# A change to a kernel

A Trainium2 kernel in raw Bass. Each change is traced through the code before it is run; then its result is given, and at the end why.

## The inputs

From the reference program:

~~~python
kernel_name = 'mk_flamingo_gated_d1_seqx_r4_4e9aef'
~~~

The reference program's inputs, by name, type and shape:

~~~text
x: float32 [8, 256, 256]
ctx_1024: float32 [8, 256, 256]
g_xattn: float32 [1]
g_ffn: float32 [1]
L0_xattn_Wq: float32 [256, 256]
L0_xattn_bq: float32 [256]
L0_xattn_Wk: float32 [256, 256]
L0_xattn_bk: float32 [256]
L0_xattn_Wv: float32 [256, 256]
L0_xattn_bv: float32 [256]
L0_xattn_Wo: float32 [256, 256]
L0_xattn_bo: float32 [256]
L0_ffn_cn_w1: float32 [256, 256]
L0_ffn_cn_b1: float32 [256]
L0_ffn_cn_w2: float32 [256, 128]
L0_ffn_cn_b2: float32 [128]
L0_ffn_cn_w3: float32 [128, 64]
L0_ffn_cn_b3: float32 [64]
L0_ffn_cn_w4: float32 [64, 1]
L0_ffn_cn_b4: float32 [1]
L0_ffn_gc_w1: float32 [256, 128]
L0_ffn_gc_b1: float32 [128]
L0_ffn_gc_w2: float32 [128, 64]
L0_ffn_gc_b2: float32 [64]
L0_ffn_gc_w3: float32 [64, 1]
L0_ffn_gc_b3: float32 [1]
L0_ffn_adaptive_range: float32 [1]
~~~

## The kernel

This version passes the check below. Parts that the changes do not touch are left out, as marked.

~~~python
import concourse.bass as bass
from concourse import mybir
from contextlib import ExitStack
FP32 = mybir.dt.float32
F32R = mybir.dt.float32r
ALU = mybir.AluOpType
ACT = mybir.ActivationFunctionType
AX = mybir.AxisListType
P = 128
B, S, D = 8, 256, 256
H = 16
DK = D // H
C = D // P
TC = S // P
HC = H // C
G = H // 4
# ... lines 17 to 25 stand in the diff
UNITS = CYCLES * PAIRS
TP = 2 * TC
N2 = 2 * S
EPS = 1e-5
STAGES = "ABCDE"
LAST = B + 1
TAIL = B + 2
class At:
    def __init__(self, base):
        self.base, self.u, self.ring = base, base % 2, base % RING
    def n(self):
        return self.base
    def back(self, n):
        return At(self.base - n)
    def count(self, per, more):
# ... lines 41 to 48 stand in the diff
    def batch(self, stage):
        lag = STAGES.index(stage)
        if not 0 <= self.base - lag < B:
            return None
        return At(self.base - lag)
def run_steps(step):
    for s in range(1, LAST + 1):
        step(Step(s))
def build(nc, x, ctx_in, g_xattn, g_ffn, wq, bq, wk, bk, wv, bv, wo, bo,
          w1, b1, w2, b2, w3, b3, w4, b4, gw1, gb1, gw2, gb2, gw3, gb3, arange, out):
    with ExitStack() as stack:
        def sb(name, shape, dt=FP32):
            return stack.enter_context(nc.sbuf_tensor(name, shape, dt))
        def sem(name):
            return stack.enter_context(nc.semaphore(name))
        stacks_at = -(-nc.sbuf_base // 32) * 32
        sb("stacks", [P, 2 * RING, HC, S])
        place = lambda name, i, shape, dt: nc.alloc_sbuf_tensor_at(name, shape, dt, offset=stacks_at + i * HC * S * 4)
        q_st = [place(f"q_st{u}", 2 * u, [P, HC, S], F32R) for u in range(RING)]
        k_st = [place(f"k_st{u}", 2 * u + 1, [P, HC, S], F32R) for u in range(RING)]
        xr = place("xr", 0, [P, B, TC, D], FP32)
        mixed = place("mixed", 2, [P, PAIRS, TP, D], FP32)
        tw = place("tw", 4, [P, B, TC, D], FP32)
        uv_2 = sb("uv_2", [P, TP, 2 * D])
        ident = sb("ident", [P, P])
        ones = sb("ones", [P, P])
        zeros = sb("zeros", [2, HC, S])
# ... lines 76 to 82 left out
        w4_col = sb("w4_col", [P, 2])
# ... lines 84 to 105 left out
        x_t = sb("x_t", [P, C, S])
# ... lines 107 to 110 left out
        ct_hi, ct_lo = (sb(f"ct_{part}", [P, 2, C, S], F32R) for part in ("hi", "lo"))
        q_hi = sb("q_hi", [P, 2, C, S], F32R)
        q_lo = sb("q_lo", [P, 2, C, S], F32R)
        k_hi = sb("k_hi", [P, 2, C, S], F32R)
        k_lo = sb("k_lo", [P, 2, C, S], F32R)
# ... lines 116 to 119 left out
        probs = sb("probs", [P, 2, 4, S])
        o_t = sb("o_t", [P, 2, G, S])
# ... lines 122 to 124 left out
        o_nt = sb("o_nt", [P, C, S])
# ... lines 126 to 134 left out
        uv_0 = sb("uv_0", [P, TP, 2 * D])
# ... lines 136 to 139 left out
        uv = [[uv_0[:, k, :] for k in range(TP)],
              [c_in[:, 0, :, :].rearrange("p t d -> p (t d)"), c_in[:, 1, :, :].rearrange("p t d -> p (t d)"),
               xn[:, :, :].rearrange("p t d -> p (t d)"), o_t[:, 0, 0:2, :].rearrange("p g s -> p (g s)")],
              [uv_2[:, k, :] for k in range(TP)],
              [x_in[:, k, :, :].rearrange("p t d -> p (t d)") for k in range(TP)]]
        x_parts = [[t[:, c, :, :] for c in range(C)] for t in (q_hi, q_lo, k_hi, k_lo)]
        x_hi, x_lo = x_parts[0::2], x_parts[1::2]
        tz = sb("tz", [P, UNITS, 2, TC])
        coup = sb("coup", [P, UNITS, 2, TC])
# ... lines 149 to 164 left out
        bank = [stack.enter_context(nc.psum_tensor(f"bank{i}", [P, 512], FP32)) for i in range(8)]
        st_bank, s1_bank, pv_bank, misc = bank[0:2], bank[2:4], bank[4], bank[5:8]
        l1_bank, uv_bank, l2_bank, gl_bank, l3_bank, l4_bank = bank[0:2], bank[2:4], bank[4], bank[5], bank[6], bank[7]
        names = """ident_done half_neg_done params_in gates_in small_in bias_in w_tp_ready w_t_copied tanh_done
            prep_done gates_ready w4_zeroed ones_done v_zeroed v_ones aggr_done rstd_added rstd_done xn_done
            c_tp_ready ct_hi_done x_tp_ready x_t_copied
            k_ready k_hi_done k_lo_done q_ready q_hi_done q_lo_done v_ready v_done
            s1_ready s1_maxed max_hi_done max_parts_done max_tp_ready max_t_copied
            st_ready exp_done pv_done o_t_copied o_tp_ready rden_done o_normed o_nt_ready o_nt_copied
            xb_done y_ready x2_done aggr2_done rstd2_added rstd2_done x2n_done x2_tp_ready state_ready
            l1_ready g1_done l2_ready g2_done l3_ready g3_done l4_ready tanh_z_done coup_done
# ... lines 176 to 182 stand in the diff
        weight_in = [sem(f"weight_in{i}") for i in range(4)]
        k_ones = [sem(f"k_ones{u}") for u in range(RING)]
        q_zeroed = [sem(f"q_zeroed{u}") for u in range(RING)]
        zeros_done = sem("zeros_done")
        stored = sem("stored")
        (ident_done, half_neg_done, params_in, gates_in, small_in, bias_in, w_tp_ready, w_t_copied, tanh_done,
         prep_done, gates_ready, w4_zeroed, ones_done, v_zeroed, v_ones, aggr_done, rstd_added, rstd_done, xn_done,
         c_tp_ready, ct_hi_done, x_tp_ready, x_t_copied,
         k_ready, k_hi_done, k_lo_done, q_ready, q_hi_done, q_lo_done, v_ready, v_done,
         s1_ready, s1_maxed, max_hi_done, max_parts_done, max_tp_ready, max_t_copied,
# ... lines 193 to 196 left out
         fin_done, signs_done, w_lo_done, ct_lo_done, bv_repeated, wo_bv_ready, wo_bv_added, out_scaled, coefficients_done, w1_split) = [sem_of[n] for n in names]
# ... lines 198 to 205 left out
        def free_bank(pe, st, use):
# ... lines 207 to 209 left out
            for back in range(1, 3 * len(order)):
                name, stage, signal, per, more = order[(i - back) % len(order)]
                at = Step(st.base + (i - back) // len(order)).batch(stage)
                if at is not None:
                    pe.wait_ge(signal, at.count(per, more))
                    break
# ... lines 216 to 221 stand in the diff
        def weight_columns(part, w):
            return part[:, w // 2, :, :].rearrange("p c n -> p (c n)")
        W_ORDER = (1, 0, 2, 3)
        block = stack.enter_context(nc.Block())
        @block.sync
# ... lines 227 to 233 stand in the diff
                             ctx_in[at.n(), :, :].rearrange("(t p) d -> p t d", p=P)).then_inc(c_loaded[at.u], 16)
            def stack_part(at, stack, i, part, o):
                sp.dma_start(stack[at.ring][i:P:PARTS, o * HC // 2:(o + 1) * HC // 2, :].bitcast(FP32),
                             part[:, at.u, o, :].bitcast(FP32)).then_inc(stacked[at.ring][o], 16)
            def stack_queries(at, blocks):
                if 0 in blocks:
                    if at.base < RING:
# ... lines 241 to 248 stand in the diff
                    stack_part(at, q_st, 2, q_hi, o)
                sp.wait_ge(q_lo_done, at.count(2, 2))
                for o in blocks:
                    stack_part(at, q_st, 1, q_lo, o)
            def stack_keys(at, blocks):
                if at.base < RING:
                    sp.wait_ge(k_ones[at.ring], 1)
                sp.wait_ge(k_hi_done, at.count(2, 2))
                for o in blocks:
                    stack_part(at, k_st, 0, k_hi, o)
                    stack_part(at, k_st, 1, k_hi, o)
                sp.wait_ge(k_lo_done, at.count(2, 2))
                for o in blocks:
                    stack_part(at, k_st, 2, k_lo, o)
            def store_max(at, half):
                sp.wait_ge(max_t_copied, at.count(2, half + 1))
                for i in range(2):
                    sp.dma_start(q_st[at.ring][MAX_ROWS[i]:P:GROUP_ROWS, half * (HC // 2):(half + 1) * (HC // 2), :].bitcast(FP32),
                                 max_t[half][i * HC * TC:(i + 1) * HC * TC, :].bitcast(FP32)).then_inc(max_stored[half], 16)
            load(At(0))
            for i, bias in enumerate((bq, bk)):
                for c in range(C):
                    sp.dma_start(bqk[:, i, c:c + 1], bias.rearrange("(o h c r a) -> o c r h a", o=C, c=C, r=DK, a=1)[c],
                                 allow_slow_non_contiguous=True).then_inc(bias_in, 16)
            for c in range(C):
                sp.dma_start(bv_col[:, c:c + 1], bv[c * P:(c + 1) * P].rearrange("(p a) -> p a", a=1),
                             allow_slow_non_contiguous=True).then_inc(bias_in, 16)
            load(At(1))
            for w, i in ((wv, 2), (wo, 3)):
                sp.dma_start(w_raw[:, i, :, :], w.rearrange("(c p) i -> p c i", p=P)).then_inc(weight_in[i], 16)
            def load_params():
                sp.dma_start(w1_sb[:, :, :], w1.rearrange("(c p) i -> p c i", p=P)).then_inc(params_in, 16)
                sp.dma_start(w2_sb[:, :, :], w2.rearrange("(c p) i -> p c i", p=P)).then_inc(params_in, 16)
# ... lines 282 to 293 stand in the diff
                if c:
                    store_max(c, 1)
                if a:
                    if a.base + 2 < B:
                        load(At(a.base + 2))
                    stack_queries(a, range(C))
# ... lines 300 to 305 stand in the diff
                sp.dma_start(out[b, :, :].rearrange("(t p) d -> p t d", p=P), x2[:, b, :, :]).then_inc(stored, 16)
            sp.wait_ge(stored, 16 * B)
        @block.gpsimd
        def _(pool):
            nc.gpsimd.memset(ident[:, :], 0.0).then_inc(ident_done, 1)
            pool.wait_ge(ident_done, 1)
            nc.gpsimd.affine_select(out=ident[:, :], in_=ident[:, :], compare_op=ALU.not_equal, fill=1.0,
                                    base=0, pattern=[[-1, P]], channel_multiplier=1).then_inc(ident_done, 1)
# ... lines 314 to 335 stand in the diff
                            (scal[:, 1:2], g_ffn.partition_broadcast(P)),
                            (scal[:, 2:3], arange.partition_broadcast(P)),
                            (scal[:, 3:4], b4.partition_broadcast(P)),
                            (scal[:, 4:5], gb3.partition_broadcast(P))), gates_in)
            def load_ffn():
                load_small(((b1_sb[:, 0:1], b1[0:P].rearrange("(p a) -> p a", a=1)),
# ... lines 342 to 348 left out
                            (w4_col[0:64, 0:1], w4),
                            (w4_col[64:P, 1:2], w4)), small_in)
# ... lines 351 to 355 left out
            def input_scale(a):
                if a.base >= 1:
                    pool.wait_ge(xn_done, a.count(1, 0))
                scale_of(mean_var, aggr_done, var_eps, rstd[:, :], a, rstd_added, rstd_done)
            def normalize_input(a):
                pool.wait_ge(rstd_done, a.count(1, 1))
                pool.wait_ge(x_tp_ready, a.count(1, 0))
                for t in range(TC):
                    last = nc.gpsimd.tensor_scalar(xn[:, t, :], x_in[:, a.n(), t, :], mean_var[:, t, 0:1], rstd[:, t:t + 1],
                                                   ALU.subtract, ALU.mult)
                last.then_inc(xn_done, 1)
# ... lines 367 to 394 left out
            def step(st):
# ... lines 396 to 398 left out
                if st.base == LAST:
                    pool.wait_ge(st_ready, 16 * (B - 1))
                    unfold(0)
                if st.base + 1 < B:
                    n = At(st.base + 1)
                    input_scale(n)
                    normalize_input(n)
# ... lines 406 to 408 left out
                if st.base == 1:
                    load_gates()
# ... lines 411 to 418 stand in the diff
            unfold(1)
            output_scale(last)
# ... lines 421 to 423 left out
        def _(pe):
            pe.wait_ge(ident_done, 2)
            def transpose_weight(i, psum):
                w = W_ORDER[i]
                pe.wait_ge(weight_in[w], 16 * C if w < 2 else 16)
                for ci in range(C):
                    for co in range(C):
                        last = nc.tensor.transpose(psum[:, ci * D + co * P:ci * D + (co + 1) * P],
                                                   w_raw[:, w, co, ci * P:(ci + 1) * P], ident[:, :])
                last.then_inc(w_tp_ready, 1)
            def transposes(psum, src, ready):
                for c in range(C):
                    for t in range(TC):
                        last = nc.tensor.transpose(psum[:, c * S + t * P:c * S + (t + 1) * P],
                                                   src[:, t, c * P:(c + 1) * P], ident[:, :])
                last.then_inc(ready, 1)
            def product(psum, pairs):
                for i, (lhs_t, rhs) in enumerate(pairs):
                    last = nc.tensor.matmul(psum, lhs_t, rhs, start=(i == 0), stop=(i == len(pairs) - 1))
# ... lines 443 to 448 left out
            def project(psum, pairs, ready):
                for co in range(C):
                    last = product(psum[:, co * S:(co + 1) * S], [(w[:, co * P:(co + 1) * P], src) for src, w in pairs])
                last.then_inc(ready, 1)
            def project_row(psum, pairs, ready, t):
                product(psum[:, t * D:(t + 1) * D], [(src[:, t * P:(t + 1) * P], w) for src, w in pairs]).then_inc(ready, 1)
            def project_rows(psum, pairs, ready):
                for t in range(TC):
# ... lines 457 to 464 stand in the diff
                g, t = j // 2, j % 2
                rows = slice(e * GROUP_ROWS, (e + 1) * GROUP_ROWS)
                return nc.tensor.matmul(st_bank[e][:, i * S:(i + 1) * S],
# ... lines 468 to 481 stand in the diff
                    for n in range(2):
                        max_bank_free(b, j, n)
# ... lines 484 to 488 left out
                elif b:
# ... lines 490 to 495 left out
                elif c:
# ... lines 497 to 502 left out
            def times_values(c, j):
# ... lines 504 to 509 left out
                for i in range(4):
                    last = nc.tensor.matmul(pv_bank[SLOT * i:SLOT * (i + 1), g % 2 * S:(g % 2 + 1) * S],
# ... lines 512 to 514 left out
            def transpose_max(st, at, half, use):
                pe.wait_ge(max_parts_done, at.count(2, half + 1))
                psum = free_bank(pe, st, use)
                if use == "max0" and at.base == B - 1:
                    pe.wait_ge(v_done, B - 1)
                    psum = max_bank(at, use)
                nc.tensor.transpose(psum[0:2 * HC * TC, 0:P],
                                    max_parts[:, half, :, :, :, :].bitcast(FP32).rearrange("p a c h t -> p (a c h t)"),
                                    ident[:, :]).then_inc(max_tp_ready, 1)
            def transpose_outputs(st, d, half):
                pe.wait_ge(o_t_copied, d.count(2, half + 1))
                psum = free_bank(pe, st, "o_a" if half == 0 else "o_b")
                for t in range(TC):
                    for i in range(2):
                        last = nc.tensor.transpose(psum[:, (2 * t + i) * P:(2 * t + i + 1) * P],
                                                   o_t[:, d.u, 2 * half + i, t * P:(t + 1) * P], ident[:, :])
                last.then_inc(o_tp_ready, 1)
            def products(p, k):
                n = TP * p + k
                if k == 0:
                    pe.wait_ge(x_parts_done, 2 * (p + 1))
                if n == 0:
                    pe.wait_ge(w1_split, 8)
                    pe.wait_ge(max_t_copied, 2 * (B - 2) + 2)
                elif n < TP:
                    pe.wait_ge(uv_done, n)
                elif n == TP:
                    pe.wait_ge(s1_maxed, 16 * B)
                elif n >= TP + 2:
                    pe.wait_ge(uv_done, n - 1)
                i = 0
                for x_part, w_part in ((x_hi, uv_hi), (x_hi, uv_lo), (x_lo, uv_hi)):
                    for ci in range(C):
                        last = nc.tensor.matmul(uv_psum(n)[:, :], x_part[p % 2][ci][:, k // TC, k % TC * P:(k % TC + 1) * P],
                                                w_part[:, ci, :], start=(i == 0), stop=(i == 3 * C - 1))
                        i += 1
                last.then_inc(uv_ready, 1)
            def layer1(n):
                p = n % PAIRS
                if n < PAIRS:
                    pe.wait_ge(uv_done, TP * (p + 1))
                    src = lambda k: uv[p][k]
                else:
                    pe.wait_ge(mixed_done, n - PAIRS + 1)
                    src = lambda k: mixed[:, p, k, :]
                if n == 0:
                    pe.wait_ge(exp_done, 16 * B)
                if n >= 1:
                    pe.wait_ge(g1_done, 2 * n)
                for co in range(C):
                    for k in range(TP):
                        last = nc.tensor.transpose(l1_bank[co][:, k * P:(k + 1) * P], src(k)[:, co * P:(co + 1) * P],
                                                   ident[:, :])
                    last.then_inc(l1_ready, 1)
            def layer2(n):
                pe.wait_ge(g1_done, 2 * n + 2)
                if n >= 1:
                    pe.wait_ge(g2_done, n)
                for ci in range(C):
                    last = nc.tensor.matmul(l2_bank[:, :], w2_sb[:, ci, :], h1[n % 2][:, ci, :],
                                            start=(ci == 0), stop=(ci == C - 1))
                last.then_inc(l2_ready, 1)
            def layer3(n):
                pe.wait_ge(g2_done, n + 1)
                if n >= 1:
                    pe.wait_ge(g3_done, n)
                for half in range(2):
                    last = nc.tensor.matmul(l3_bank[64 * half:64 * (half + 1), 0:S], w3_sb[:, :],
                                            h2[n % 2][:, half * S:(half + 1) * S], start=True, stop=True)
                last.then_inc(l3_ready, 1)
            def layer4(n):
                pe.wait_ge(g3_done, n + 1)
                if n == 0:
                    pe.wait_ge(state_ready, 2 * (B - 1))
                if n >= 1:
                    pe.wait_ge(tanh_z_done, n)
                for t in range(TC):
                    last = nc.tensor.matmul(l4_bank[:, 2 * t:2 * t + 2], h3[n % 2][:, t * P:(t + 1) * P], w4_col[:, :],
                                            start=True, stop=True)
                last.then_inc(l4_ready, 1)
            def output_bias():
                pe.wait_ge(bv_repeated, C)
                pe.wait_ge(w_t_copied, 4)
                product(misc[0][:, 0:D], [(x2n[:, ci, 0:P], wqo[:, 1, ci, :]) for ci in range(C)]
                        ).then_inc(wo_bv_ready, 1)
            def transpose_context(st, a):
                pe.wait_ge(c_loaded[a.u], a.count_of_parity(16))
                transposes(free_bank(pe, st, "c_t"), c_in[:, a.u, :, :], c_tp_ready)
# ... lines 603 to 611 left out
            def project_v(st, b, t):
                if b.base == 0:
                    pe.wait_ge(w_t_copied, 4)
                    pe.wait_ge(w_lo_done, 2)
                if b.base == B - 1:
                    pe.wait_ge(max_t_copied, b.count(2, 1))
                psum = free_bank(pe, st, "v") if t == 0 else misc[bank_of("v")]
                project_row(psum, times_kv((ct_hi[:, b.u, :, :], ct_lo[:, b.u, :, :]), 1), v_ready, t)
# ... lines 620 to 625 left out
            def transpose_state(st, e):
                pe.wait_ge(x2n_done, e.count(1, 1))
                if e.base == B - 4:
                    pe.wait_ge(uv_done, TP)
                transposes(free_bank(pe, st, "x2_t"), x2n, x2_tp_ready)
            def step(st):
                a, b, c, d, e = (st.batch(x) for x in STAGES)
                a = a if st.base >= 2 else None
                for j in range(8):
# ... lines 635 to 648 left out
                    if j == 1:
# ... lines 650 to 653 left out
                        if st.base == LAST:
# ... lines 655 to 669 left out
                    if j == 6:
                        if e and st.base < LAST:
                            transpose_state(st, e)
                        if b:
# ... lines 674 to 687 stand in the diff
            project_k(Step(0), At(0))
            transpose_x(Step(1), At(1))
            transpose_weight(2, weight_bank[2])
            transpose_weight(3, weight_bank[3])
            transpose_context(Step(1), At(1))
            project_q(Step(1), At(1))
            project_k(Step(1), At(1))
            run_steps(step)
            tail, last = Step(TAIL), At(B - 1)
            times_values(last, 7)
# ... lines 698 to 720 stand in the diff
                                       start=(ci == 0), stop=(ci == C - 1))
            ins.then_inc(gl_ready, 1)
            products(3, 0)
            pe.wait_ge(gl_done, 1)
            nc.tensor.matmul(gl_bank[0:64, 64:64 + B], gw2_sb[:, :], gh1[:, :], start=True, stop=True).then_inc(gl_ready, 1)
            products(3, 1)
            pe.wait_ge(gl_done, 2)
# ... lines 728 to 744 stand in the diff
                for c in range(C):
                    act.dma_start(w_raw[:, i, c, :], w.rearrange("(o h c r) i -> o c r h i", o=C, c=C, r=DK)[c]).then_inc(weight_in[i], 16)
            def copy_weight(i, psum):
                w = W_ORDER[i]
                act.wait_ge(w_tp_ready, i + 1)
                nc.scalar.copy(weight_columns(wkv_hi if w in (1, 2) else wqo, w), psum[:, :]).then_inc(w_t_copied, 1)
            def split_hi(p):
                act.wait_ge(state_ready, 2 * (2 * p + 2))
# ... lines 753 to 759 stand in the diff
                    nc.scalar.copy(x_hi[p % 2][ci], state[:, 2 * p:2 * p + 2, ci, :]).then_inc(x_hi_done, 1)
            def copy_uv(p, k):
                act.wait_ge(uv_ready, TP * p + k + 1)
                nc.scalar.copy(uv[p][k], uv_psum(TP * p + k)[:, :]).then_inc(uv_done, 1)
            def project_hi(at, i, dst, ready, done, psum):
# ... lines 765 to 767 left out
                for c in range(C):
                    nc.scalar.activation(dst[:, at.u, c, :], psum[:, c * S:(c + 1) * S], ACT.Identity,
                                         bias=bqk[:, i, c:c + 1]).then_inc(done, 1)
            def gelu1(n):
                for co in range(C):
                    act.wait_ge(l1_ready, 2 * n + co + 1)
                    if co == 0 and n >= 2:
                        act.wait_ge(l2_ready, n - 1)
                    nc.scalar.activation(h1[n % 2][:, co, :], l1_bank[co][:, :], ACT.Gelu,
                                         bias=b1_sb[:, co:co + 1]).then_inc(g1_done, 1)
            def gelu2(n):
                act.wait_ge(l2_ready, n + 1)
                if n >= 2:
                    act.wait_ge(l3_ready, n - 1)
                nc.scalar.activation(h2[n % 2], l2_bank[:, :], ACT.Gelu, bias=b2_sb[:, :]).then_inc(g2_done, 1)
            def gelu3(n):
                act.wait_ge(l3_ready, n + 1)
                if n >= 2:
                    act.wait_ge(l4_ready, n - 1)
                nc.scalar.activation(h3[n % 2], l3_bank[:, 0:S], ACT.Gelu, bias=b3_sb[:, :]).then_inc(g3_done, 1)
# ... lines 788 to 794 left out
            def tanh_z(n):
                act.wait_ge(l4_ready, n + 1)
                nc.scalar.activation(tz[:, n, :, :].rearrange("p h t -> p t h"),
                                     l4_bank[:, 0:2 * TC].rearrange("p (t h) -> p t h", h=2), ACT.Tanh,
                                     bias=half_b[:, 0:1], scale=0.5).then_inc(tanh_z_done, 1)
            def copy_context(a):
                act.wait_ge(c_tp_ready, a.count(1, 1))
                nc.scalar.copy(ct_hi[:, a.u, :, :].rearrange("p c s -> p (c s)"), misc[bank_of("c_t")][:, :]).then_inc(ct_hi_done, 1)
            def copy_x_t(a):
                act.wait_ge(x_tp_ready, a.count(1, 1))
                nc.scalar.copy(x_t[:, :, :].rearrange("p c s -> p (c s)"), misc[bank_of("x_t")][:, :]).then_inc(x_t_copied, 1)
            def split_q(a):
                project_hi(a, 0, q_hi, q_ready, q_hi_done, misc[bank_of("q")])
            def split_k(a):
                project_hi(a, 1, k_hi, k_ready, k_hi_done, misc[bank_of("k")])
# ... lines 810 to 817 left out
            def copy_normed(d):
                act.wait_ge(o_nt_ready, d.count(1, 1))
                nc.scalar.copy(o_nt[:, :, :].rearrange("p c s -> p (c s)"), misc[bank_of("o_nt")][:, :]).then_inc(o_nt_copied, 1)
            def copy_values(b):
# ... lines 822 to 824 left out
                nc.scalar.copy(v_sl[:, b.u, :, :, 0:DK], misc[bank_of("v")][:, :].rearrange("p (t h e) -> p t h e", t=TC, e=DK)
                               ).then_inc(v_done, 1)
            def copy_state(e, psum):
                act.wait_ge(x2_tp_ready, e.count(1, 1))
                for ci in range(C):
                    nc.scalar.activation(state[:, e.n(), ci, :], psum[:, ci * S:(ci + 1) * S], ACT.Identity,
                                         accum_out=sums[:, ci, e.n():e.n() + 1]).then_inc(state_ready, 1)
            def step(st):
                a, b, c, d, e = (st.batch(x) for x in STAGES)
                a = a if st.base >= 2 else None
                for j in range(8):
                    if c:
                        for i in range(2):
# ... lines 838 to 841 left out
                            nc.scalar.activation(probs[:, j % 2, 2 * e_row:2 * e_row + 2, :].rearrange("p i s -> p (i s)"),
                                                 st_bank[e_row][:, :], ACT.Exp, scale=DK ** -0.5).then_inc(exp_done, 1)
                    if j == 0:
                        if d:
                            copy_outputs(d, 1)
                        if a:
                            copy_context(a)
                        if c:
                            copy_max(c, 1, "max1")
                    if j == 1:
                        if a:
                            copy_x_t(a)
                        if st.base == LAST:
                            copy_state(e, misc[bank_of("x2_t")])
# ... lines 856 to 869 left out
                    if j == 7 and e and st.base < LAST:
                        copy_state(e, misc[bank_of("x2_t")])
                    if st.base == B:
                        if j == 1:
# ... lines 874 to 893 stand in the diff
            copy_weight(2, weight_bank[2])
            copy_weight(3, weight_bank[3])
            copy_context(At(1))
# ... lines 897 to 899 left out
            last = At(B - 1)
            copy_outputs(last, 1)
# ... lines 902 to 921 stand in the diff
            act.wait_ge(gl_ready, 2)
            nc.scalar.activation(gh2[:, :], gl_bank[0:64, 64:64 + B], ACT.Gelu, bias=gb2_sb[:, :]).then_inc(gl_done, 1)
            copy_uv(3, 1)
            act.wait_ge(gl_ready, 3)
# ... lines 926 to 946 stand in the diff
            for b in range(2 * (PAIRS - 2), B - 1):
                scale_residual(b)
        @block.vector
        def _(dve):
            nc.vector.memset(ones[:, :], 1.0).then_inc(ones_done, 1)
            nc.vector.memset(k_st[0][:, :, :].bitcast(FP32), 1.0).then_inc(k_ones[0], 1)
            def low_part(dst, psum, hi, hi_done, count, done):
                dve.wait_ge(hi_done, count)
                nc.vector.tensor_tensor(dst, psum, hi.bitcast(FP32), ALU.subtract).then_inc(done, 1)
            def weight_lo(i):
                w = W_ORDER[i]
                low_part(weight_columns(wkv_lo, w), weight_bank[i][:, :], weight_columns(wkv_hi, w), w_t_copied, i + 1, w_lo_done)
# ... lines 959 to 964 left out
            def prepare_gates():
                dve.wait_ge(wo_bv_ready, 1)
                dve.wait_ge(gates_in, 16 * 6)
                nc.vector.tensor_tensor(bo_bc[:, :], bo_bc[:, :], misc[0][:, 0:D], ALU.add).then_inc(wo_bv_added, 1)
# ... lines 969 to 996 left out
                                                   ).then_inc(w1_split, 1)
            def max_of(b, j):
# ... lines 999 to 1005 stand in the diff
                    dve.wait_ge(max_tp_ready, at.count(2, half - 1))
                nm = neg_max[:, half, :, :, :].rearrange("p c h t -> p c (h t)")
                hi, lo = (max_parts[:, half, i, :, :, :].rearrange("p c h t -> p c (h t)") for i in range(2))
                dve.wait_ge(s1_maxed, at.count(16, 8 * (half + 1)))
                nc.vector.tensor_copy(hi, nm)
# ... lines 1011 to 1017 stand in the diff
                    dve.wait_ge(xn_done, n.count(1, 0))
                dve.drain()
                for t in range(TC):
                    nc.vector.bn_aggr(mean_var[:, t, :], stats[:, t, :]).then_inc(aggr_done, 1)
            def residual_sum(d):
                dve.wait_ge(y_ready, d.count(1, 1))
                dve.wait_ge(xb_done, d.count(2, 2))
                nc.vector.scalar_tensor_tensor(x2[:, d.n(), :, :].rearrange("p t d -> p (t d)"),
                                               misc[0][:, :], tanh_g[:, 0:1], x_b[:, :, :].rearrange("p t d -> p (t d)"),
# ... lines 1027 to 1034 left out
            def project_lo(at, i, hi, lo, hi_done, done, psum):
                dve.wait_ge(hi_done, at.count(2, 2))
                for c in range(C):
                    nc.vector.scalar_tensor_tensor(lo[:, at.u, c, :], psum[:, c * S:(c + 1) * S], bqk[:, i, c:c + 1],
                                                   hi[:, at.u, c, :].bitcast(FP32), ALU.add, ALU.subtract).then_inc(done, 1)
            def norm_outputs(d, half):
                dve.wait_ge(o_tp_ready, d.count(2, half + 1))
                src = misc[bank_of("o_a")][:, :].rearrange("p (t h e) -> p t h e", t=TC, e=SLOT)
# ... lines 1043 to 1055 left out
            def split_context(a):
                low_part(flat(ct_lo[:, a.u, :, :]), misc[bank_of("c_t")][:, :], flat(ct_hi[:, a.u, :, :]), ct_hi_done, a.count(1, 1), ct_lo_done)
            def normalize_input(a):
                dve.wait_ge(rstd_done, a.count(1, 1))
                if a.base >= 1:
                    dve.wait_ge(x_tp_ready, a.count(1, 0))
                for t in range(TC):
                    last = nc.vector.tensor_scalar(xn[:, t, :], x_in[:, a.n(), t, :], mean_var[:, t, 0:1], rstd[:, t:t + 1],
                                                   ALU.subtract, ALU.mult)
                last.then_inc(xn_done, 1)
            def low_q(a):
                project_lo(a, 0, q_hi, q_lo, q_hi_done, q_lo_done, misc[bank_of("q")])
            def low_k(a):
                project_lo(a, 1, k_hi, k_lo, k_hi_done, k_lo_done, misc[bank_of("k")])
            def step(st):
                a, b, c, d, e = (st.batch(x) for x in STAGES)
                a = a if st.base >= 2 else None
                for j in range(8):
# ... lines 1074 to 1076 left out
                        split_max(b, 0)
                    if b:
# ... lines 1079 to 1090 stand in the diff
                    if j == 4 and a:
                        low_k(a)
# ... lines 1093 to 1097 left out
                        prepare_signs()
                    if st.base == 2:
# ... lines 1100 to 1126 stand in the diff
            norm_outputs(last, 1)
            residual_sum(last)
# ... lines 1129 to 1159 left out
            def turn_v(p):
                for k in range(TP):
                    nc.vector.scalar_tensor_tensor(v_of(p, k), u_of(p, k), column(minus_c1[:, p, :, :], k), v_of(p, k),
                                                   ALU.mult, ALU.add)
            for n in range(UNITS):
# ... lines 1165 to 1170 left out
                if cycle < CYCLES - 1:
                    for k in range(TP):
# ... lines 1173 to 1208 left out
def kernel(**inputs):
# ... lines 1210 to 1219 left out
    args.append(nc.dram_tensor("out_0_dram", (B, S, D), _mybir.dt.float32, kind="ExternalOutput").ap())
# ... lines 1221 to 1223 left out
~~~

## The check

Each version is built for the chip and then run in the instruction-level simulator with its race detector on. The run must end, and the outputs must be finite and agree with the reference within bounds. A version can fail by a data race, a semaphore race, a deadlock, NaN or inf, wrong values, a read of memory that it has not written, or a refusal by the build. The simulator fills memory that was never written with NaN and refuses most reads of bytes that still belong to an earlier tile.

## Change 1, to the kernel above

~~~diff
--- before.py
+++ after.py
@@ -17,9 +17,10 @@
 SLOT = 32
 GROUP_ROWS = 64
 PARTS = 4
+WARM = 18
 MAX_ROWS = (GROUP_ROWS - 5, GROUP_ROWS - 1)
 RING = 3
-STACKED = (16 * 7, 16 * 6)
+STACKED = 16 * 6
 MAX_STORED = 16 * C
 CYCLES = 3
 PAIRS = B // 2
@@ -41,8 +42,9 @@
         return per * self.base + more
     def count_of_parity(self, per):
         return per * (self.base // 2 + 1)
-    def count_of_ring(self, per):
-        return per * (self.base // RING + 1)
+    def count_stacked(self, o):
+        uses = self.base // RING
+        return STACKED * (uses + 1) + (16 * uses if o == 0 else 0)
 class Step:
     def __init__(self, base):
         self.base = base
@@ -176,7 +178,7 @@
             x_hi_done x_parts_done uv_ready uv_done mixed_done xr_done tw_done gl_ready gl_done base_done fin_done signs_done
             w_lo_done ct_lo_done bv_repeated wo_bv_ready wo_bv_added out_scaled coefficients_done w1_split""".split()
         sem_of = {n: sem(n) for n in names}
-        x_loaded = [sem(f"x_loaded{u}") for u in range(2)]
+        x_loaded = [sem(f"x_loaded{n}") for n in range(B)]
         c_loaded = [sem(f"c_loaded{u}") for u in range(2)]
         stacked = [[sem(f"stacked{u}{o}") for o in range(C)] for u in range(RING)]
         max_stored = [sem(f"max_stored{half}") for half in range(2)]
@@ -216,6 +218,8 @@
             return misc[m]
         def max_bank(at, use):
             return misc[1] if use == "max0" and at.base == B - 1 else misc[bank_of(use)]
+        def max_psum(b, j, i):
+            return st_bank[i] if b.base == 0 and j % 2 else s1_bank[i]
         def uv_psum(n):
             return misc[2] if n < TP else uv_bank[n % 2]
         weight_bank = [pv_bank, misc[0], st_bank[0], st_bank[1]]
@@ -227,7 +231,7 @@
         def _(sp):
             def load(at):
                 sp.dma_start(x_in[:, at.n(), :, :],
-                             x[at.n(), :, :].rearrange("(t p) d -> p t d", p=P)).then_inc(x_loaded[at.u], 16)
+                             x[at.n(), :, :].rearrange("(t p) d -> p t d", p=P)).then_inc(x_loaded[at.base], 16)
                 if at.base >= 2:
                     sp.wait_ge(c_tp_ready, at.back(2).count(1, 1))
                 sp.dma_start(c_in[:, at.u, :, :],
@@ -241,8 +245,8 @@
                         sp.wait_ge(q_zeroed[at.ring], 1)
                     else:
                         sp.wait_ge(st_ready, at.back(RING).count(16, 16))
-                    sp.wait_ge(zeros_done, 1)
-                    sp.dma_start(q_st[at.ring][MAX_ROWS[0]:P:GROUP_ROWS, :, :].bitcast(FP32), zeros[:, :, :]).then_inc(stacked[at.ring][0], 16)
+                        sp.wait_ge(zeros_done, 1)
+                        sp.dma_start(q_st[at.ring][MAX_ROWS[0]:P:GROUP_ROWS, :, :].bitcast(FP32), zeros[:, :, :]).then_inc(stacked[at.ring][0], 16)
                 sp.wait_ge(q_hi_done, at.count(2, 2))
                 for o in blocks:
                     stack_part(at, q_st, 0, q_hi, o)
@@ -282,12 +286,12 @@
                 sp.dma_start(w3_sb[:, :], w3).then_inc(params_in, 16)
                 sp.dma_start(gw1_sb[:, :, :], gw1.rearrange("(c p) i -> p c i", p=P)).then_inc(params_in, 16)
                 sp.dma_start(gw2_sb[:, :], gw2).then_inc(params_in, 16)
+            load(At(2))
             for n in range(2):
                 for o in range(C):
                     stack_queries(At(n), (o,))
                     stack_keys(At(n), (o,))
-                load(At(n + 2))
-            load_params()
+            load(At(3))
             def step(st):
                 a, b, c = st.batch("A"), st.batch("B"), st.batch("C")
                 a = a if st.base >= 2 else None
@@ -300,6 +304,8 @@
                     stack_keys(a, range(C))
                 if b:
                     store_max(b, 0)
+                if st.base == 1:
+                    load_params()
             run_steps(step)
             for i, b in enumerate((*range(B - 2), B - 1, B - 2)):
                 sp.wait_ge(fin_done, TC * (i + 1))
@@ -314,22 +320,22 @@
             nc.gpsimd.memset(half_neg[:, :], -0.5).then_inc(half_neg_done, 1)
             nc.gpsimd.memset(eps[:, :], EPS).then_inc(half_neg_done, 1)
             pool.wait_ge(half_neg_done, 2)
-            nc.gpsimd.memset(zeros[:, :, :], 0.0).then_inc(zeros_done, 1)
-            nc.gpsimd.memset(q_st[1][:, :, :].bitcast(FP32), 0.0).then_inc(q_zeroed[1], 1)
+            nc.gpsimd.memset(q_st[0][:, :, :].bitcast(FP32), 0.0).then_inc(q_zeroed[0], 1)
             def load_small(pairs, done):
                 for dst, src in pairs:
                     pool.dma_start(dst, src, allow_slow_non_contiguous=True).then_inc(done, 16)
             def zero_rest():
-                pool.wait_ge(rstd_done, 1)
+                nc.gpsimd.memset(q_st[1][:, :, :].bitcast(FP32), 0.0).then_inc(q_zeroed[1], 1)
                 nc.gpsimd.memset(k_st[1][:, :, :].bitcast(FP32), 1.0).then_inc(k_ones[1], 1)
-                nc.gpsimd.memset(q_st[2][:, :, :].bitcast(FP32), 0.0).then_inc(q_zeroed[2], 1)
-                nc.gpsimd.memset(k_st[2][:, :, :].bitcast(FP32), 1.0).then_inc(k_ones[2], 1)
-                nc.gpsimd.memset(w4_col[:, :], 0.0).then_inc(w4_zeroed, 1)
-                pool.wait_ge(w4_zeroed, 1)
                 nc.gpsimd.memset(v_sl[:, :, :, :, DK:SLOT].rearrange("p u t h e -> p (u t h) e"), 0.0).then_inc(v_zeroed, 1)
                 pool.wait_ge(v_zeroed, 1)
                 nc.gpsimd.memset(v_sl[:, :, :, :, DK:DK + 1].rearrange("p u t h e -> p (u t h) e"), 1.0).then_inc(v_ones, 1)
                 pool.wait_ge(v_ones, 1)
+                nc.gpsimd.memset(q_st[2][:, :, :].bitcast(FP32), 0.0).then_inc(q_zeroed[2], 1)
+                nc.gpsimd.memset(k_st[2][:, :, :].bitcast(FP32), 1.0).then_inc(k_ones[2], 1)
+                nc.gpsimd.memset(zeros[:, :, :], 0.0).then_inc(zeros_done, 1)
+                nc.gpsimd.memset(w4_col[:, :], 0.0).then_inc(w4_zeroed, 1)
+                pool.wait_ge(w4_zeroed, 1)
             def load_gates():
                 load_small(((bo_bc[:, :], bo.partition_broadcast(P)),
                             (scal[:, 0:1], g_xattn.partition_broadcast(P)),
@@ -411,8 +417,9 @@
                 if st.base == 2:
                     load_ffn()
             input_scale(At(0))
+            input_scale(At(1))
+            normalize_input(At(1))
             zero_rest()
-            input_scale(At(1))
             run_steps(step)
             last = At(B - 1)
             residual(last)
@@ -457,8 +464,9 @@
                     last = product(psum[:, t * D:(t + 1) * D], [(src[:, t * P:(t + 1) * P], w) for src, w in pairs])
                 last.then_inc(ready, 1)
             def max_product(b, j, i, t):
+                psum = max_psum(b, j, i)
                 rows = slice(i * GROUP_ROWS, (i + 1) * GROUP_ROWS - 1)
-                return nc.tensor.matmul(s1_bank[i][:, t * S:(t + 1) * S],
+                return nc.tensor.matmul(psum[:, t * S:(t + 1) * S],
                                         q_st[b.ring][rows, j, t * P:(t + 1) * P], k_st[b.ring][rows, j, :],
                                         start=True, stop=True)
             def exp_product(c, j, e, i):
@@ -468,14 +476,21 @@
                                         k_st[c.ring][rows, 2 * g + i, t * P:(t + 1) * P], q_st[c.ring][rows, 2 * g + i, :],
                                         start=True, stop=True)
             def max_bank_free(b, j, n):
-                if b.base > 0 or 2 * j + n >= 2:
+                if b.base > 0:
                     pe.wait_ge(s1_maxed, b.count(16, 2 * j + n - 1))
+                elif j >= 2:
+                    pe.wait_ge(s1_maxed, 2 * j + n - 3)
+                elif j == 1:
+                    pe.wait_ge(w_t_copied, 4)
+                    pe.wait_ge(w_lo_done, 2)
             def exp_bank_free(c, j, n):
                 if c.base > 0 or 2 * j + n >= 2:
                     pe.wait_ge(exp_done, c.count(16, 2 * j + n - 1))
+                else:
+                    pe.wait_ge(s1_maxed, 16)
             def scores(b, c, j):
                 if b and j % 4 == 0:
-                    pe.wait_ge(stacked[b.ring][j // 4], b.count_of_ring(STACKED[j // 4]))
+                    pe.wait_ge(stacked[b.ring][j // 4], b.count_stacked(j // 4))
                 if c and j % 4 == 0:
                     pe.wait_ge(max_stored[j // 4], c.count(MAX_STORED, MAX_STORED))
                 if b and c:
@@ -674,14 +689,18 @@
                             project_v(st, b, 1)
                     if st.base == B and 2 <= j < 2 + TP:
                         products(0, j - 2)
-                    if st.base == LAST and j < TP:
-                        products(1, j)
+                    if st.base == LAST and 1 <= j < 1 + TP:
+                        products(1, j - 1)
+                    if st.base == LAST and j >= 6:
+                        products(2, j - 6)
                 if st.base == 2:
                     output_bias()
+            for _ in range(WARM):
+                nc.tensor.transpose(misc[1][:, 0:P], ident[:, :], ident[:, :])
             transpose_weight(0, weight_bank[0])
             transpose_weight(1, weight_bank[1])
+            transpose_context(Step(0), At(0))
             transpose_x(Step(0), At(0))
-            transpose_context(Step(0), At(0))
             pe.wait_ge(w_t_copied, 2)
             project_q(Step(0), At(0))
             pe.wait_ge(w_lo_done, 1)
@@ -698,23 +717,23 @@
             transpose_outputs(tail, last, 0)
             layer1(0)
             transpose_state(tail, At(B - 2))
+            products(2, 2)
             transpose_outputs(tail, last, 1)
+            layer1(1)
             layer2(0)
-            layer1(1)
             transpose_normed(tail, last)
-            products(2, 0)
             layer3(0)
             layer2(1)
             project_y(tail, last)
             layer4(0)
             layer3(1)
-            for k in range(1, TP):
-                products(2, k)
+            products(2, 3)
+            layer1(2)
             layer4(1)
             pe.wait_ge(x2n_done, B)
             pe.wait_ge(x2_done, B)
             transposes(misc[0], x2n, x2_tp_ready)
-            layer1(2)
+            layer2(2)
             pe.wait_ge(state_ready, 2 * B)
             for ci in range(C):
                 ins = nc.tensor.matmul(gl_bank[:, 0:B], gw1_sb[:, ci, :], sums[:, ci, :],
@@ -728,17 +747,20 @@
             nc.tensor.matmul(gl_bank[:, 128:128 + B], gw3_rep[:, :], gh2[:, :], start=True, stop=True).then_inc(gl_ready, 1)
             products(3, 2)
             products(3, 3)
-            for n in range(3, UNITS + 2):
+            layer1(3)
+            layer3(2)
+            layer4(2)
+            layer1(4)
+            layer2(3)
+            for n in range(5, UNITS + 2):
                 if n < UNITS:
                     layer1(n)
                 if n == UNITS:
                     layer2(n - 1)
-                if n - 2 >= 2:
-                    layer3(n - 2)
+                layer3(n - 2)
                 if n < UNITS:
                     layer2(n - 1)
-                if n - 2 >= 2:
-                    layer4(n - 2)
+                layer4(n - 2)
         @block.scalar
         def _(act):
             for i, w in ((1, wk), (0, wq)):
@@ -753,7 +775,7 @@
                 if p < 2:
                     for last in (B - 3, B - 2, B - 1):
                         for o in range(C):
-                            act.wait_ge(stacked[last % RING][o], At(last).count_of_ring(STACKED[o]))
+                            act.wait_ge(stacked[last % RING][o], At(last).count_stacked(o))
                 else:
                     act.wait_ge(uv_ready, TP * (p - 1))
                 for ci in range(C):
@@ -874,20 +896,22 @@
                             split_hi(0)
                         if 2 <= j < 2 + TP:
                             copy_uv(0, j - 2)
-                        if j == 7:
+                    if st.base == LAST:
+                        if j == 0:
                             split_hi(1)
-                    if st.base == LAST:
-                        if j < TP:
-                            copy_uv(1, j)
+                        if 1 <= j < 1 + TP:
+                            copy_uv(1, j - 1)
                         if j == 5:
                             split_hi(2)
+                        if j >= 6:
+                            copy_uv(2, j - 6)
                 if st.base == 2:
                     act.wait_ge(gates_in, 16 * 6)
                     nc.scalar.activation(tanh_g[:, :], scal[:, 0:2], ACT.Tanh).then_inc(tanh_done, 1)
             copy_weight(0, weight_bank[0])
             copy_weight(1, weight_bank[1])
+            copy_context(At(0))
             copy_x_t(At(0))
-            copy_context(At(0))
             split_q(At(0))
             split_k(At(0))
             copy_x_t(At(1))
@@ -902,20 +926,20 @@
             act.wait_ge(prep_done, 1)
             gelu1(0)
             copy_state(At(B - 2), misc[bank_of("x2_t")])
+            copy_uv(2, 2)
+            gelu1(1)
             gelu2(0)
-            gelu1(1)
             copy_normed(last)
             gelu3(0)
-            copy_uv(2, 0)
             gelu2(1)
             tanh_z(0)
             gelu3(1)
-            for k in range(1, TP):
-                copy_uv(2, k)
+            copy_uv(2, 3)
+            gelu1(2)
             tanh_z(1)
             copy_state(last, misc[0])
             split_hi(3)
-            gelu1(2)
+            gelu2(2)
             act.wait_ge(gl_ready, 1)
             nc.scalar.activation(gh1[:, :], gl_bank[:, 0:B], ACT.Gelu, bias=gb1_sb[:, :], scale=1.0 / S).then_inc(gl_done, 1)
             copy_uv(3, 0)
@@ -926,21 +950,24 @@
             nc.scalar.activation(gz[:, :], gl_bank[:, 128:128 + B], ACT.Tanh, bias=half_b[:, 1:2], scale=0.5).then_inc(gl_done, 1)
             copy_uv(3, 2)
             copy_uv(3, 3)
-            for n in range(3, UNITS + 2):
+            gelu1(3)
+            gelu3(2)
+            tanh_z(2)
+            gelu1(4)
+            gelu2(3)
+            for n in range(5, UNITS + 2):
                 if n < UNITS:
                     gelu1(n)
                 if n == UNITS:
                     gelu2(n - 1)
-                if n - 2 >= 2:
-                    gelu3(n - 2)
+                gelu3(n - 2)
                 if n < UNITS:
                     gelu2(n - 1)
                 if n == UNITS:
                     scale_residual(2 * (PAIRS - 3))
                 if n == UNITS + 1:
                     scale_residual(2 * (PAIRS - 3) + 1)
-                if n - 2 >= 2:
-                    tanh_z(n - 2)
+                tanh_z(n - 2)
                 if n == UNITS - 1:
                     for b in range(2 * (PAIRS - 3)):
                         scale_residual(b)
@@ -999,7 +1026,7 @@
                 for i in range(2):
                     dve.wait_ge(s1_ready, b.count(16, 2 * j + i + 1))
                     nc.vector.tensor_reduce(neg_max[:, j // 4, i, j % 4, :],
-                                            s1_bank[i][:, :].rearrange("p (t s) -> p t s", t=TC),
+                                            max_psum(b, j, i)[:, :].rearrange("p (t s) -> p t s", t=TC),
                                             AX.X, ALU.max, negate=True).then_inc(s1_maxed, 1)
             def split_max(at, half):
                 if at.base >= 1:
@@ -1011,7 +1038,7 @@
                 dve.drain()
                 nc.vector.tensor_tensor(lo, nm, hi.bitcast(FP32), ALU.subtract).then_inc(max_parts_done, 1)
             def input_statistics(n):
-                dve.wait_ge(x_loaded[n.u], n.count_of_parity(16))
+                dve.wait_ge(x_loaded[n.base], 16)
                 for t in range(TC):
                     nc.vector.bn_stats(stats[:, t, :], x_in[:, n.n(), t, :])
                 if n.base >= 1:
@@ -1079,12 +1106,14 @@
                         max_of(b, j)
                     if j == 0 and d:
                         norm_outputs(d, 0)
+                    if j == 0 and st.base == 1:
+                        low_k(At(1))
                     if j == 1 and a:
                         split_context(a)
                     if j == 2:
                         if d:
                             norm_outputs(d, 1)
-                        if st.base + 1 < B:
+                        if 1 < st.base and st.base + 1 < B:
                             input_statistics(At(st.base + 1))
                     if j == 3 and a:
                         low_q(a)
@@ -1100,27 +1129,25 @@
                         split_w1(j)
                     if st.base == B and j == 1:
                         split_lo(0)
-                    if st.base == B and j == 7:
+                    if st.base == LAST and j == 0:
                         split_lo(1)
-                    if st.base == LAST and j == 6:
+                    if st.base == LAST and j == 5:
                         split_lo(2)
                 if st.base == 2:
                     prepare_gates()
                 if st.base == 3:
                     prepare_ffn()
             input_statistics(At(0))
-            nc.vector.memset(q_st[0][:, :, :].bitcast(FP32), 0.0).then_inc(q_zeroed[0], 1)
             normalize_input(At(0))
+            input_statistics(At(1))
             weight_lo(0)
-            input_statistics(At(1))
             split_context(At(0))
             low_q(At(0))
-            normalize_input(At(1))
             low_k(At(0))
+            split_context(At(1))
             prepare_values()
-            split_context(At(1))
+            input_statistics(At(2))
             low_q(At(1))
-            low_k(At(1))
             run_steps(step)
             last = At(B - 1)
             norm_outputs(last, 0)
~~~

### Trace

1. The diff in order.
 - `WARM = 18`; `STACKED` becomes the scalar 96; `count_stacked(o)` replaces `count_of_ring`.
 - `x_loaded` becomes eight semaphores, and `load` and `input_statistics` follow.
 - `max_psum` sends odd j of batch 0 to `st_bank`.
 - SP: the zero-row DMA runs only for base >= RING; `load(At(2))` moves ahead of the stacking; `load_params` moves to step 1.
 - Pool: `q_st[0]` memset arrives, `zero_rest` is reordered without its rstd wait, `normalize_input(At(1))` arrives.
 - PE: new bank waits, warm-up transposes into `misc[1]`, context before x, products(1) and (2) shifted, tail reordered.
 - ACT mirrors the PE changes. DVE: `low_k(At(1))` goes into step 1, stats(2) into the prologue, split_lo moves.

2. Stacked counts. `stack_queries` gives three DMAs per o and `stack_keys` three: 6 x 16 = 96. Bases 0..2 have no zero DMA, so 96 is right. Base 3, o=0: 96x2 + 16 = 208, against 6+6+1 = 13 DMAs = 208. Base 6, o=0: 288 + 32 = 320, against 18+2 = 20 DMAs. For o=1: 96, 192, 288. `split_hi` waits for base 5 (208) and bases 6 and 7 (320), all attainable. The next use of a ring slot follows `sp.wait_ge(st_ready, at.back(RING).count(16, 16))`, so increments do not mix.

3. Is row 59 of the first use still zero? Each `q_st` is memset whole, and `q_zeroed[at.ring]` is waited on for base < RING. Slot 0 is now cleared by Pool, slot 1 in `zero_rest` after the At(1) normalisation, slot 2 later. `zeros` is read only from base 3, after `zeros_done`. No unwritten read here.

4. Prologue statistics. DVE: stats(0), normalize(0) (rstd_done 1, xn_done becomes 1), stats(1) (x_loaded[1], xn_done >= 1). Pool: input_scale(1) waits xn_done 1; normalize_input(1) waits rstd_done >= 2 and x_tp_ready >= 1, then xn_done = 2. `x_in` batch 1 is covered for Pool through aggr and rstd, since DVE waited on its load. The write of `xn` follows PE's x_tp_ready 1. Could the two engines' xn_done increments race? The Pool increment follows x_tp_ready 1, whose transposes follow the DVE increment, so they are ordered. stats(2) waits x_loaded[2] and, before bn_aggr overwrites `mean_var`, xn_done >= 2. Step 1 skips stats by `1 < st.base`, so batch 2 is counted once.

5. Does SP block? `load(At(2))` waits c_tp_ready >= 1, from PE's context transpose, which needs load(0) and the weights already issued. `load(At(3))` waits 2; PE reaches transpose_context(1) without stacks of batch 1. Loads 4..7 come in steps 2..5.

6. low_k(At(1)) now follows max_of(0,0) on DVE. That needs s1_ready 2, which needs stacked[0][0] = 96, and SP issues those before it waits for batch 1's k_lo_done. PE's project_k(1) precedes the steps. SP then obtains k_lo_done 4, load(3) and store_max. No cycle in the printed lines. The bank is released by `free_bank`, which waits on the previous user's signal; its order list is left out, as are the PE lines at the start of a step.

7. Context before x at Step 0: PE and ACT swap together. Steps also take context first on ACT, while prologue step 1 keeps x first, as before. The bank map is not printed, so whether the two share a bank cannot be read.

8. Warm-up: `ident` is ready by `pe.wait_ge(ident_done, 2)`. `misc[1]` is outside `weight_bank`, and no other engine reads it before a later PE write. Matmuls complete in program order on TensorE (the Trainium skill's TensorE page), so these end before any signalled use.

9. Batch 0 maxima. j=0 uses fresh s1_bank. j=1 uses st_bank, which held weights 2 and 3: `w_t_copied` 4 covers ACT's copies, and `w_lo_done` 2 covers the low part of wv; wo has none. For j >= 2 the overwritten tile is (j-2, n), whose maximum is count 2(j-2)+n+1 = 2j+n-3, exactly the wait: j=2,n=0 gives 1; j=7,n=1 gives 12. Batch 1, j=0 waits 15 and 16, above the 13 and 14 needed for s1_bank. The first exps wait s1_maxed 16, so st_bank's last maximum (j=7) is read. DVE reads through the same `max_psum`. The `elif b` body is left out; the printed helpers fit.

10. Steps 8 and 9. split_hi(1) at LAST j=0 needs state_ready 8, met; split_lo(1) follows on DVE at j=0. products(1,0) at j=1: x_parts_done 4, s1_maxed 128. Then n=6 waits uv_done 5, n=7 waits 6. Does copy_uv(1,3) into `o_t[:,0,0:2]` clobber batch 6? It moves later, from j=3 to j=4, behind more PE reads, so the change only delays it. split_hi(2) needs state_ready 12; copy_state(5) at j=1 gives it, and uv_ready 4 frees `q_hi`. products(2,0) at j=6 waits x_parts_done 6 and uv_done 7; products(2,1) waits 8. ACT copies at j=6 and 7 into `uv_2`, which has no alias printed.

11. Tail pairing, PE against ACT. products(2,2) waits uv_done 9 (10 reached); ACT copies after copy_state(6). layer1(1) waits uv_done 8 and g1_done 2; gelu1(1) precedes gelu2(0), and layer2(0) follows layer1(1). layer3(0) waits g2_done 1; layer2(1) g1_done 4. layer4(0), layer3(1), then products(2,3) waits 10 and copy_uv(2,3) gives 12. layer1(2) waits 12; gelu1(2) needs l2_ready 1. layer4(1) pairs with tanh_z(1). layer2(2) waits g1_done 6; gelu2(2) comes after split_hi(3), needs l2_ready 3 and l3_ready 1, both met. products(3,0) waits uv_done 11, met.

12. After products(3,3): PE layer1(3), layer3(2), layer4(2), layer1(4), layer2(3); ACT gelu1(3), gelu3(2), tanh_z(2), gelu1(4), gelu2(3). gelu1(4) writes h1[0] after l2_ready 3, so layer2(2) has read it. layer2(3) reads h1[1]; gelu1(5) waits l2_ready 4. layer1(4) waits mixed_done 1, produced from unit 0; the DVE loop's waits are partly left out. The loop from n=5 does layer3(3) and layer4(3); n=12 does layer2(11), layer3(10) and layer4(10); n=13 ends with layer3(11) and layer4(11). Every unit appears once.

13. `load_params` at step 1 precedes split_w1 in step 2, and SP reaches it once max_t_copied is 1. w4_col's DMA still follows the `w4_zeroed` wait. Six more semaphores stay under the 256 on the core, of which some are reserved.

14. Weighing: no fault appears in counts, banks or order. The riskiest new access is batch 0's maxima in st_bank, closed by `pe.wait_ge(s1_maxed, 2 * j + n - 3)`, the weight waits and `pe.wait_ge(s1_maxed, 16)`. Residual doubt lies in the unprinted bank order around the moved context transpose and low_k. The forecast is a pass.

Verdict before the run: it passes the check (chance of passing: 82 in 100).

### Result

The version passed the check. It also gave the right result on a Trainium2 chip.

## Why change 1 passed

A near version failed with a semaphore race:

~~~text
SemaphoreRace: SP (I-73) increments semaphore 184:x_loaded0 from 16 to 32 and is not ordered after DVE (I-3607)'s wait for it >= 16, which can be met by SP (I-61) (incremented it to 16) and also by this update: on hardware the wait may pass after either.
~~~

From that version to this one:

~~~diff
--- before.py
+++ after.py
@@ -179,5 +179,5 @@
             w_lo_done ct_lo_done bv_repeated wo_bv_ready wo_bv_added out_scaled coefficients_done w1_split""".split()
         sem_of = {n: sem(n) for n in names}
-        x_loaded = [sem(f"x_loaded{u}") for u in range(2)]
+        x_loaded = [sem(f"x_loaded{n}") for n in range(B)]
         c_loaded = [sem(f"c_loaded{u}") for u in range(2)]
         stacked = [[sem(f"stacked{u}{o}") for o in range(C)] for u in range(RING)]
@@ -232,5 +232,5 @@
             def load(at):
                 sp.dma_start(x_in[:, at.n(), :, :],
-                             x[at.n(), :, :].rearrange("(t p) d -> p t d", p=P)).then_inc(x_loaded[at.u], 16)
+                             x[at.n(), :, :].rearrange("(t p) d -> p t d", p=P)).then_inc(x_loaded[at.base], 16)
                 if at.base >= 2:
                     sp.wait_ge(c_tp_ready, at.back(2).count(1, 1))
@@ -1039,5 +1039,5 @@
                 nc.vector.tensor_tensor(lo, nm, hi.bitcast(FP32), ALU.subtract).then_inc(max_parts_done, 1)
             def input_statistics(n):
-                dve.wait_ge(x_loaded[n.u], n.count_of_parity(16))
+                dve.wait_ge(x_loaded[n.base], 16)
                 for t in range(TC):
                     nc.vector.bn_stats(stats[:, t, :], x_in[:, n.n(), t, :])
~~~

The easiest break is the early `load(At(2))`. In the kernel before the change it came after `stack_queries(At(0), ...)`, whose `sp.wait_ge(q_lo_done, at.count(2, 2))` is met by DVE's `low_q(At(0))`, issued after `input_statistics(At(0))`. That ordered it behind DVE's wait. Now it precedes the stacking, and inside `load` the x DMA stands before `sp.wait_ge(c_tp_ready, ...)`, so nothing holds it behind that wait, nor behind the first load's increment.

With two semaphores, batches 0 and 2 share `x_loaded0`. The near version's message says so: SP raises it from 16 to 32, unordered after DVE's wait for >= 16. I-61 is likely `load(At(0))`, I-73 `load(At(2))` and I-3607 the wait in `input_statistics(At(0))`.

The version that passed uses `x_loaded[at.base]` and `dve.wait_ge(x_loaded[n.base], 16)`: each semaphore takes one DMA and one value. `x_in[:, at.n(), :, :]` is already one slice per batch, so data never collided.

The deciding rule is the message's: a wait must not be satisfiable by a later increment that is ordered neither after the wait nor after the increments that the wait counts. The Trainium skill's DMA page gives the chip's reason: with two DMAs in flight on one semaphore, early engine increments of the second can fill the first's count. The near version on a chip: not run.

The trace in hindsight. The forecast was right. Steps 4 and 5 came nearest: step 4 puts stats(2) on x_loaded[2] and step 5 the early load on c_tp_ready. Neither says that the x DMA precedes that wait, or that eight semaphores are what keeps it safe, so the main risk was passed over. Steps 6, 7 and 8 rested partly on the left-out bank order, and step 9 on a left-out `elif b` body; the pass settles these doubts for the simulator, and the chip run gave the right result.

To carry over. When a DMA load is moved ahead of waits that ordered it after a consumer's wait on an earlier load, check whether both loads increment the same semaphore. Separate data slices do not help; separate semaphores do.
